# A change to a kernel

A Trainium2 kernel in raw Bass for eight cores. Each change is traced through the code before it is run; then its result is given, and at the end why.

## The inputs

From the reference program:

~~~python
kernel_name = 'mk_conv_preact_d2_conv_nchw8_758457'
_drawn_inputs = setup_inputs
def setup_inputs(seed: int = 0):
    np.random.seed(seed)
    _w = jnp.asarray
    def _rec_inputs():
        import jax
        import jax.numpy as jnp
        _gk = jax.random.key(seed)
        x = 1.508e-05 + 1 * jax.random.normal(jax.random.fold_in(_gk, 1), (8, 8, 1024, 1024), jnp.float32)
        return x
    x = _rec_inputs()
    def _L0_conv_setup():
        import jax, jax.numpy as jnp
        from jax import lax
        import numpy as np
        K = 13
        SIGMA = 6.0
        C = 8
        PAD = K // 2
        def _scipy_gaussian_kernel_2d(kernel_size: int, sigma: float) -> np.ndarray:
            radius = int(4.0 * sigma + 0.5)
            x = np.arange(-radius, radius + 1, dtype=np.float64)
            g1d = np.exp(-0.5 / (sigma * sigma) * x * x)
            g1d /= g1d.sum()
            delta = np.zeros(kernel_size, dtype=np.float64)
            delta[kernel_size // 2] = 1.0
            padded = np.pad(delta, radius, mode='symmetric')
            k1d = np.convolve(padded, g1d, mode='valid')
            k2d = np.outer(k1d, k1d)
            return k2d.astype(np.float32)
        key = jax.random.key(seed)
        x = jax.random.normal(key, (8, C, 1024, 1024), dtype=jnp.float32)
        k2d = _scipy_gaussian_kernel_2d(K, SIGMA)
        w = jnp.tile(jnp.asarray(k2d)[None, None], (C, 1, 1, 1))
        return {'x': x, 'w': w}
    _L0_conv_all = _L0_conv_setup()
    _L0_conv_in = {k: v for k, v in _L0_conv_all.items() if k in ('w', )}
    del _L0_conv_all
    def _L1_conv_setup():
        import jax, jax.numpy as jnp
        import numpy as np
        from jax import lax
        TEMPERATURE = 1.0
        def binarize(w, temperature=TEMPERATURE):
            replace = jnp.clip(w, -1.0, 1.0)
            mean = jnp.mean(jnp.abs(w), axis=(-1, -2, -3), keepdims=True)
            binary = jnp.sign(jnp.clip(w / max(temperature, 0.0), -1.0, 1.0))
            return (lax.stop_gradient(binary - replace) + replace) * mean
        key = jax.random.key(seed)
        k1, k2, k3 = jax.random.split(key, 3)
        x = jax.random.normal(k1, (16, 8, 1024, 1024), dtype=jnp.float32)
        weight = jax.random.normal(k2, (8, 8, 3, 3), dtype=jnp.float32)
        bias = jax.random.normal(k3, (8,), dtype=jnp.float32)
        return {'x': x, 'weight': weight, 'bias': bias}
    _L1_conv_all = _L1_conv_setup()
    _L1_conv_in = {k: v for k, v in _L1_conv_all.items() if k in ('weight', 'bias', )}
    del _L1_conv_all
    return {
        "x": x,
        "L0_conv_w": _L0_conv_in["w"],
        "L1_conv_weight": _L1_conv_in["weight"],
        "L1_conv_bias": _L1_conv_in["bias"],
    }
def setup_inputs(seed=0):
    import zlib
    import numpy as np
    out = dict(_drawn_inputs(seed))
    spreads = {}
    factors = {'L0_conv_w': 24.349}
    for name, (base, spread) in spreads.items():
        noise = np.random.default_rng([zlib.crc32(name.encode()), seed]).standard_normal(out[name].shape)
        drawn = base * np.exp(spread * noise) if base else spread * noise
        out[name] = jnp.asarray(drawn.astype(out[name].dtype))
    for name, factor in factors.items():
        out[name] = (out[name] * factor).astype(out[name].dtype)
    return out
~~~

## The kernel

This version passes the check below. Parts that the changes do not touch are left out, as marked.

~~~python
CORES, C, H, W = 8, 8, 1024, 1024
NCH = C
GROUP_CH = 2
NG = NCH // GROUP_CH
P = 128
K0, PAD0 = 13, 6
RB, CB = 16, 8
A_OUT, J_OUT = H // RB, W // CB
J_IN = J_OUT + 2
CH = CB // 2
P_HALF = RB * CH
SUB = 3
TRIPLES = A_OUT // SUB
A_IN = A_OUT + 1
PARTS = 4
SUM, ALT, BELOW, ABOVE = range(PARTS)
BLK_W = 3 * P
NB = 2 * BLK_W
TAP_SPLIT = (RB - PAD0) * CB
NW = PARTS * BLK_W
XCOLS = A_IN * J_IN
EDGE = (H * W - (A_IN - 2) * RB * (J_IN - 3) * CB) // P
P_T = 8
A_T = SUB * P_T
TILES = -(-TRIPLES // P_T)
CHUNKS = NCH * TILES
GROUP_CHUNKS = GROUP_CH * TILES
STEPS = PARTS * TILES
PIECES = 2 * TILES
PIECE_ROWS = [A_T // 2 * n for n in range(PIECES - 1)]
PIECE_ROWS += [(PIECE_ROWS[-1] + A_IN) // 2, A_IN]
PX = P_T * J_IN
PY = P_T * J_OUT
ROW_ORDER = (1, 2, 0)
NBN = 16
UNIT_STEPS = (1, 2, 3, 2) * 4
WEIGHT_STEP = (8, 5)
RING = 6
LEAD = PARTS
SIGNS_CHUNK = CHUNKS - GROUP_CHUNKS
GSCALE = 16.0
WSCALE = 1024.0
EPS = 1e-5
WIN, STEP = 16, 14
NWIN = (H - WIN) // STEP + 1
UNITS = -(-NWIN // 2)
UN = 8
FIRST_PIECES = ((slice(0, 1), slice(0, CB // 2)), (slice(0, 1), slice(CB // 2, CB)), (slice(1, 2), slice(0, CB)))
def build(nc, xb, edge, band, w0, centre, bias0, band1, band1_edge, w1, bias1, gmask, y1, y2):
    from contextlib import ExitStack
    import concourse.bass as bass
    from concourse import mybir
    F32, F16 = mybir.dt.float32, mybir.dt.float16
    ALU, ACT, AX = mybir.AluOpType, mybir.ActivationFunctionType, mybir.AxisListType
    RADD = bass.bass_isa.ReduceOp.add
    def after(engine, signal, count):
        if count > 0:
            engine.wait_ge(signal, count)
    with ExitStack() as ctx:
        def sb(name, shape, dt=F32):
            return ctx.enter_context(nc.sbuf_tensor(name, shape, dt))
        def sem(name):
            return ctx.enter_context(nc.semaphore(name))
        acc = ctx.enter_context(nc.psum_tensor("acc", [P, 8, 512], F32))
# ... lines 65 to 82 left out
            half_sum[:, 0:GROUP_CH * K0 * K0], yst[:, 0:(NCH - GROUP_CH) * K0 * K0])]
        xbn = sb("xbn", [P, (2 * NBN + 1) * 6])
        mv, wmax, bias_c = sb("mv", [P, 2]), sb("wmax", [P, C]), sb("bias_c", [P, NCH])
        pool_gate, dve_gate, act_gate = sb("pool_gate", [P, 4]), sb("dve_gate", [P, 1]), sb("act_gate", [P, 1])
        msum, vpart, vsum, dev, var, root, rroot, twice, rsig, sigma, total = [
            sb(n, [P, 1]) for n in ("msum", "vpart", "vsum", "dev", "var", "root", "rroot", "twice", "rsig", "sigma",
                                    "total")]
        mean, unmean, unmean2 = [sb(n, [P, NG]) for n in ("mean", "unmean", "unmean2")]
        gain = [sb(f"gain{s}", [P, 1]) for s in range(2)]
# ... lines 92 to 96 left out
        UC = 2 * W
        JP = J_OUT + 2
# ... lines 99 to 108 left out
        w1s = sb("w1s", [P, C * 9])
        wabs, oscale, bias_p = sb("wabs", [P, 1]), sb("oscale", [P, 1]), sb("bias_p", [P, 1])
        mask = sb("mask", [P, NG])
        part_sums, all_sums = sb("part_sums", [P, 2 * NCH]), sb("all_sums", [P, 2 * NCH])
        own, own_sums, moments = sb("own", [P, NCH]), sb("own_sums", [P, 2 * NCH]), sb("moments", [P, 2])
        sel = sb("sel", [P, NG])
        mean_x, mean_y, vr, rt, rrt, tw, rs, gain_y, shift_n = [
# ... lines 116 to 119 left out
        const_loaded, w0_first_loaded, w0_rest_loaded = [
            sem(n) for n in ("const_loaded", "w0_first_loaded", "w0_rest_loaded")]
        signs_loaded = sem("signs_loaded")
        gate_ready, act_gate_ready = sem("gate_ready"), sem("act_gate_ready")
        wmax_ready, dve_step = sem("wmax_ready"), sem("dve_step")
        part_mean_ready, mean_summed, mean_ready = sem("part_mean_ready"), sem("mean_summed"), sem("mean_ready")
        part_var_ready, var_summed = sem("part_var_ready"), sem("var_summed")
        var_ready, root_ready, gain_ready = sem("var_ready"), sem("root_ready"), sem("gain_ready")
        wgain_ready, centre_added, whi_ready, wlo_ready, weights_ready = (
            sem("wgain_ready"), sem("centre_added"), sem("whi_ready"), sem("wlo_ready"), sem("weights_ready"))
        mixed_ready, centred, last_centred, last_row_ready = (
            sem("mixed_ready"), sem("centred"), sem("last_centred"), sem("last_row_ready"))
        hi_ready, lo_ready = sem("hi_ready"), sem("lo_ready")
        side_ready = [sem(f"side_ready{r}") for r in range(RING)]
        part_done, half_sum_ready, half_alt_ready, shared_ready, rows_ready, squared = (
            sem("part_done"), sem("half_sum_ready"), sem("half_alt_ready"), sem("shared_ready"), sem("rows_ready"),
            sem("squared"))
        y_stored = [sem(f"y_stored{s}") for s in range(2)]
        yin_loaded = [sem(f"yin_loaded{s}") for s in range(UN)]
        signs_ready, sums_ready, sums_done = sem("signs_ready"), sem("sums_ready"), sem("sums_done")
# ... lines 140 to 146 left out
        def has_last_row(n):
            return n % TILES == TILES - 1
        def triples(n, part):
            q = min(P_T, TRIPLES - P_T * (n % TILES))
            return q + 1 if part in (BELOW, ABOVE) and has_last_row(n) else q
        def part_rows(t, q):
            return t.rearrange("p (a j) -> p a j", j=J_IN)[:, 0:q, :]
        def part_source(n, part):
            q = triples(n, part)
            if part in (SUM, ALT):
                return part_rows(mixed[:, part * PX:(part + 1) * PX], q)
            return x_rows(n, 1 if part == BELOW else 0, q)
        def x_rows(n, d, q):
            a = A_T * (n % TILES) + d
            return xv[n // TILES % 3][:, a:a + SUB * (q - 1) + 1:SUB, :]
        def y_rows(n, i, q):
            s = n % 2
            tile = yst[:, s * SUB * PY:(s + 1) * SUB * PY].rearrange("p (a j) -> p a j", j=J_OUT)
            return tile[:, i:i + SUB * (q - 1) + 1:SUB, :]
        def middle_rows(t, q):
            return t[:, 0:q * J_OUT].rearrange("p (a j) -> p a j", j=J_OUT)
        def sums(part, q):
            banks = acc[:, 2 * part:2 * part + 2, :].rearrange("p b (a j) -> p (b a) j", j=J_OUT)
            return banks[:, 0:q, :]
        def own_triples(n, i):
            return len(range(A_T * (n % TILES) + i, min(A_T * (n % TILES + 1), A_OUT), SUB))
        def piece_of(k, n):
            return piece_loaded[k % 3][n], 16 * (k // 3 + 1)
        def tile_stored(n):
            return y_stored[n % 2], 16 * (n // 2 + 1)
        def windows(u):
            return range(min(2, NWIN - 2 * u))
        def unit_added(u):
            return added[u % UN], u // UN + 1
        def unit_stored(u):
            twice = (u % 4 == 0) + (u == UNITS - 1)
            return stored[u % 4], 16 * (u // 4 + 1 + twice)
        block = ctx.enter_context(nc.Block())
        @block.sync
        def _(sp):
            def load_piece(k, n):
                cols = slice(PIECE_ROWS[n] * J_IN, PIECE_ROWS[n + 1] * J_IN)
                sp.dma_start(xs[k % 3][:, cols], xb[k, :, cols]).then_inc(piece_loaded[k % 3][n], 16)
            def load_w0(dst, k0, k1, loaded):
                sp.dma_start(dst, w0[k0:k1].partition_broadcast(P)).then_inc(loaded, 16)
            def load_band(k):
                after(sp, wlo_ready, k)
                sp.dma_start(bandf[:], band[k]).then_inc(band_loaded, 16)
            def load_edge(g):
                sp.dma_start(edges[g % 2], edge[g]).then_inc(edge_loaded[g % 2], 16)
            def stack_side(m):
                r = m % RING
                sp.wait_ge(hi_ready, m + 1)
                sp.dma_start(side[r][0:P_HALF], hi[r][0:P_HALF]).then_inc(side_ready[r], 16)
                sp.wait_ge(lo_ready, m + 1)
                sp.dma_start(side[r][P_HALF:P], lo[r][0:P_HALF]).then_inc(side_ready[r], 16)
            def store_tile(n):
                k, t = divmod(n, TILES)
                s, q = n % 2, RB * A_T * t
                a = min(A_T, A_OUT - A_T * t)
                tile = yst[:, s * SUB * PY:s * SUB * PY + a * J_OUT]
                sp.wait_ge(rows_ready, SUB * (n + 1))
                rows = y1[k:k + 1, q:q + RB * a, :].rearrange("k (a r) w -> (k r) a w", r=RB)
                rows = rows.rearrange("r a (c j) -> r c a j", c=CB)
                rows = rows.rearrange("r c a j -> (r c) a j")
                sp.dma_start(rows, tile.rearrange("p (a j) -> p a j", a=a)).then_inc(y_stored[s], 16)
            def load_unit(u):
                s = u % UN
                if u >= UN:
                    sp.wait_ge(*unit_added(u - UN))
                for w in windows(u):
                    q = STEP * (2 * u + w)
                    sp.dma_start(yin[s][:, w * W:(w + 1) * W],
                                 y1[:, q:q + WIN, :].rearrange("c q w -> q c w")).then_inc(yin_loaded[s], 16)
# ... lines 221 to 249 left out
            LEAD_U = 6
            FIRST_UNITS = [PARTS * CHUNKS - back for back in (6, 5, 3, 2)]
# ... lines 252 to 290 left out
        def _(pool):
            def mix(n, part):
                q = triples(n, ALT)
                one, two = {SUM: (1, 2), ALT: (2, 1), BELOW: (3, 1), ABOVE: (0, 2)}[part]
                if part == SUM:
                    k, t = divmod(n, TILES)
                    for i in range(2 * t, min(2 * t + 3, PIECES)):
                        pool.wait_ge(*piece_of(k, i))
                if part in (SUM, ALT):
                    after(pool, lo_ready, PARTS * (n - 1) + part + 1)
                else:
                    pool.wait_ge(mixed_ready, PARTS * n + part)
                nc.gpsimd.tensor_tensor(part_source(n, part)[:, 0:q, :], x_rows(n, one, q), x_rows(n, two, q),
                                        ALU.add if part == SUM else ALU.subtract).then_inc(mixed_ready, 1)
            def add_halves(n):
                q = triples(n, ALT)
                total = middle_rows(half_alt, q)
                pool.wait_ge(half_alt_ready, n + 1)
                nc.gpsimd.tensor_tensor(total, total, middle_rows(half_sum, q), ALU.add).then_inc(shared_ready, 1)
            def reduce_mean(g):
                pool.wait_ge(part_mean_ready, g + 1)
                nc.gpsimd.tensor_tensor(pool_gate[:, 0:1], pool_gate[:, 1:2], pool_gate[:, 2:3], ALU.add)
                nc.gpsimd.partition_all_reduce(msum[:], mv[:, 0:1], P, RADD).then_inc(mean_summed, 1)
            def reduce_var(g):
                pool.wait_ge(part_var_ready, g + 1)
                nc.gpsimd.tensor_tensor(pool_gate[:, 0:1], pool_gate[:, 1:2], pool_gate[:, 2:3], ALU.add)
                nc.gpsimd.partition_all_reduce(vsum[:], vpart[:], P, RADD).then_inc(var_summed, 1)
            nc.gpsimd.memset(pool_gate[:], 0.0).then_inc(gate_ready, 1)
            pool.wait_ge(gate_ready, 1)
            for n in range(CHUNKS):
                g, first = divmod(n, GROUP_CHUNKS)
                k, t = divmod(n, TILES)
                if first == 0 and g >= 1:
                    reduce_mean(g)
                mix(n, SUM)
                if n == 0:
                    mix(n, ALT)
                    reduce_mean(0)
                if first == 0:
                    reduce_var(g)
                    if n >= 2:
                        add_halves(n - 2)
                if n == 0:
                    mix(n, BELOW)
                if n >= 1:
                    mix(n, ALT)
                if n >= 1:
                    mix(n, BELOW)
                if n >= 2 and first:
                    add_halves(n - 2)
                mix(n, ABOVE)
            add_halves(CHUNKS - 2)
            add_halves(CHUNKS - 1)
            pool.wait_ge(sums_ready, 1)
            nc.gpsimd.partition_all_reduce(all_sums[:], part_sums[:], P, RADD).then_inc(sums_done, 1)
        @block.tensor
        def _(pe):
            for m in range(PARTS * CHUNKS):
                n, part = divmod(m, PARTS)
                k, r, q = n // TILES, m % RING, triples(n, part)
                if part == SUM:
                    after(pe, half_sum_ready, n)
                    pe.wait_ge(weights_ready, 4 * k + 1)
                elif part == ALT:
                    after(pe, half_alt_ready, n)
                    after(pe, rows_ready, SUB * (n - 1) + 1 if n >= 1 else 0)
                    pe.wait_ge(weights_ready, 4 * k + 4)
                elif n >= 1:
                    pe.wait_ge(rows_ready, SUB * (n - 1) + part)
                pe.wait_ge(lo_ready, m + 1)
                own = triples(n, ALT) if part == BELOW else q
                products = [(part, r, slice(a, min(a + 4, own))) for a in (0, 4)]
                if part == ABOVE and has_last_row(n):
                    products.append((BELOW, (m - 1) % RING, slice(q - 1, q)))
                for wt, srcs in ((whi, (hi, lo)), (wlo, (hi,))):
                    if part == SUM and wt is wlo:
                        pe.wait_ge(weights_ready, 4 * k + 3)
                    for j in range(2):
                        for src in srcs:
                            for of, ring, rows in products:
                                w = of * BLK_W + j * P
                                nc.tensor.matmul(sums(part, q)[:, rows, :], wt[k % 2][:, w:w + P],
                                                 part_rows(src[ring], q)[:, rows, j:j + J_OUT],
                                                 start=(j == 0 and wt is whi and src is hi and of == part), stop=False)
                pe.wait_ge(side_ready[r], 32 * (m // RING + 1))
                for wt in (whi, wlo):
                    for of, ring, rows in products[::-1]:
# ... lines 378 to 381 left out
                mm.then_inc(part_done, 1)
            pe.wait_ge(signs_ready, 1)
            pe.wait_ge(half_sum_ready, CHUNKS)
            pe.wait_ge(half_alt_ready, CHUNKS)
            pe.wait_ge(rows_ready, SUB * CHUNKS)
            def convolve(u, wins, halves=(0, 1), first_halves=False):
                for tap in (1, 0, 2):
                    wt = sign[:, tap * P:(tap + 1) * P]
                    if first_halves and tap != 1:
                        pe.wait_ge(first_split_ready, 1)
                    for win in wins:
                        for part in range(2):
                            src = u_parts[u % 4][:, win, part]
                            first, last = tap == 1 and part == 0, tap == 2 and part == 1
                            for half in halves:
                                if first_halves and tap == 1:
                                    pe.wait_ge((first_hi_ready, first_lo_ready)[part], half + 1)
                                out = acc[:, 4 * (u % 2) + 2 * win + half, :]
                                c0, c1 = 4 * half, 4 * half + 4
                                if tap == 0 and half == 0:
                                    nc.tensor.matmul(out[:, J_OUT:], wt, src[:, 0:3, 1:1 + J_OUT],
                                                     start=False, stop=False)
                                    mm = nc.tensor.matmul(out[:, 0:J_OUT], wt, src[:, CB - 1, 0:J_OUT],
                                                          start=False, stop=False)
                                elif tap == 2 and half == 1:
                                    nc.tensor.matmul(out[:, 0:3 * J_OUT], wt, src[:, 5:8, 1:1 + J_OUT],
                                                     start=False, stop=False)
                                    mm = nc.tensor.matmul(out[:, 3 * J_OUT:], wt, src[:, 0, 2:2 + J_OUT],
                                                          start=False, stop=last)
                                else:
                                    mm = nc.tensor.matmul(out, wt, src[:, c0 + tap - 1:c1 + tap - 1, 1:1 + J_OUT],
                                                          start=first, stop=last)
                return mm
            convolve(0, (0,), first_halves=True)
            pe.wait_ge(u_split_ready, 1)
            convolve(0, (1,)).then_inc(u_conv_done, 1)
            for u in range(1, UNITS):
                pe.wait_ge(u_split_ready, u + 1)
                if u >= 2:
                    pe.wait_ge(*unit_added(u - 2))
                if u + 1 < UNITS:
                    convolve(u, windows(u)).then_inc(u_conv_done, 1)
# ... lines 424 to 427 left out
        def _(act):
            def take_root(g):
                act.wait_ge(var_ready, g + 1)
                nc.scalar.activation(root[:], var[:], ACT.Sqrt).then_inc(root_ready, 1)
            def centre_sum(n):
                g = n // GROUP_CHUNKS
                act.wait_ge(mixed_ready, PARTS * n + SUM + 1)
                act.wait_ge(mean_ready, g + 1)
                src = part_source(n, SUM)
                nc.scalar.activation(src, src, ACT.Identity, bias=unmean2[:, g:g + 1]).then_inc(centred, 1)
            def centre_last_rows(n):
                k, g = n // TILES, n // GROUP_CHUNKS
                rows = xv[k % 3][:, A_IN - 2:A_IN, :]
                nc.scalar.activation(rows, rows, ACT.Identity, bias=unmean[:, g:g + 1]).then_inc(last_centred, 1)
                act.wait_ge(last_centred, k + 1)
# ... lines 443 to 455 left out
            def copy_half_sum(n):
                k, q = n // TILES, triples(n, SUM)
                act.wait_ge(part_done, PARTS * n + SUM + 1)
                if n >= 1:
                    act.wait_ge(shared_ready, n)
                    act.wait_ge(rows_ready, SUB * (n - 1) + 1)
                nc.scalar.activation(middle_rows(half_sum, q), sums(SUM, q), ACT.Identity, bias=level[:, k:k + 1],
                                     scale=half_scale[:, k:k + 1]).then_inc(half_sum_ready, 1)
            def copy_half_alt(n):
                k, q = n // TILES, triples(n, ALT)
                act.wait_ge(part_done, PARTS * n + ALT + 1)
                after(act, rows_ready, SUB * n)
                nc.scalar.activation(middle_rows(half_alt, q), sums(ALT, q), ACT.Identity,
                                     scale=half_scale[:, k:k + 1]).then_inc(half_alt_ready, 1)
            def finish_last_row(n):
                k, q = n // TILES, triples(n, ABOVE)
                act.wait_ge(part_done, PARTS * n + ABOVE + 1)
                act.wait_ge(rows_ready, SUB * n + 1)
                nc.scalar.activation(y_rows(n, 0, q)[:, q - 1, :], sums(ABOVE, q)[:, q - 1, :], ACT.Identity,
                                     bias=level[:, k:k + 1], scale=unscale[:, k:k + 1],
                                     accum_out=last_sum[:, k:k + 1]).then_inc(last_row_ready, 1)
            def square_rows(n, i):
                k, q, done = n // TILES, own_triples(n, i), SUB * n + ROW_ORDER.index(i)
                junk = square_buf[:, done % 2 * PY:done % 2 * PY + q * J_OUT].rearrange("p (a j) -> p a j", j=J_OUT)
                act.wait_ge(rows_ready, done + 1)
                after(act, squared, done - 1)
                nc.scalar.activation(junk, y_rows(n, i, q), ACT.Square, bias=unlevel[:, k:k + 1],
                                     accum_out=ysq[:, done:done + 1]).then_inc(squared, 1)
            def high_weights(k):
                act.wait_ge(wgain_ready, k + 1)
                act.wait_ge(centre_added, k + 1)
                after(act, part_done, STEPS * (k - 1))
                nc.scalar.activation(whi[k % 2][:, NB:], bandf[:], ACT.Identity,
                                     scale=wgain[k % 2][:]).then_inc(whi_ready, 1)
            act.wait_ge(act_gate_ready, 1)
            nc.scalar.activation(act_gate[:], act_gate[:], ACT.Sqrt)
            take_root(0)
# ... lines 493 to 497 left out
            for n in range(CHUNKS):
                k, t = divmod(n, TILES)
                g, tile = divmod(n, GROUP_CHUNKS)
                for part in range(PARTS):
# ... lines 502 to 517 left out
                        square_rows(n - 1, 1)
                        if has_last_row(n - 1):
                            finish_last_row(n - 1)
                    if part == ABOVE and tile == GROUP_CHUNKS - 2 and g + 1 < NG:
                        take_root(g + 1)
            square_rows(CHUNKS - 1, 1)
            square_rows(CHUNKS - 1, 2)
# ... lines 525 to 542 left out
            def first_high(u, ws, cs, ready):
                dst = u_parts[u][:, ws, 0, cs, 1:1 + J_OUT]
                src = yin[u].rearrange("p (w c j) -> p w c j", c=CB, j=J_OUT)[:, ws, cs]
                nc.scalar.activation(dst, src, ACT.Identity, bias=shift_n[:], scale=gain_y[:]).then_inc(ready, 1)
            def window_borders(u, w, lows, ready):
                dst = u_parts[u][:, w]
                act.wait_ge(first_lo_ready, lows)
                nc.scalar.activation(dst[:, :, CB - 1, 0:1], dst[:, :, 0, 1:2], ACT.Identity)
                nc.scalar.activation(dst[:, :, 0, J_OUT + 1:J_OUT + 2],
                                     dst[:, :, CB - 1, J_OUT:J_OUT + 1], ACT.Identity).then_inc(ready, 1)
            def borders(u):
                dst = u_parts[u % 4][:, 0:len(windows(u))]
                act.wait_ge(u_lo_ready, u)
                nc.scalar.activation(dst[:, :, :, CB - 1, 0:1], dst[:, :, :, 0, 1:2], ACT.Identity)
                nc.scalar.activation(dst[:, :, :, 0, J_OUT + 1:J_OUT + 2],
                                     dst[:, :, :, CB - 1, J_OUT:J_OUT + 1], ACT.Identity).then_inc(u_split_ready, 1)
# ... lines 559 to 573 left out
        def _(dve):
            steps = [0]
            def link(ins):
                steps[0] += 1
                ins.then_inc(dve_step, 1)
                dve.wait_ge(dve_step, steps[0])
            def x_stats(g, start, stop):
                for unit in range(start, stop):
                    c, n = divmod(unit, NBN)
                    k = GROUP_CH * g + c
                    a0, a1 = 1 + 4 * n, min(1 + 4 * (n + 1), A_IN - 1)
                    for i in range(PIECES):
                        if (a0 if n else 0) <= PIECE_ROWS[i] < a1:
                            dve.wait_ge(*piece_of(k, i))
                    last = nc.vector.bn_stats(xbn[:, unit * 6:(unit + 1) * 6], xv[k % 3][:, a0:a1, 1:J_IN - 2])
                    if unit == GROUP_CH * NBN - 1:
                        link(last)
            def edge_stats(g):
                dve.wait_ge(edge_loaded[g % 2], 16 * (g // 2 + 1))
                nc.vector.bn_stats(xbn[:, 2 * NBN * 6:], edges[g % 2])
            def x_mean_parts(g):
                nc.vector.memset(dve_gate[:], 0.0)
                nc.vector.bn_aggr(mv[:], xbn[:]).then_inc(part_mean_ready, 1)
            def x_var_parts(g):
                dve.wait_ge(mean_summed, g + 1)
                link(nc.vector.scalar_tensor_tensor(out=dev[:], in0=msum[:], scalar=1.0 / P, in1=mv[:, 0:1],
                                                    op0=ALU.mult, op1=ALU.subtract))
                nc.vector.scalar_tensor_tensor(out=vpart[:], in0=dev[:], scalar=dev[:], in1=mv[:, 1:2],
                                               op0=ALU.mult, op1=ALU.add).then_inc(part_var_ready, 1)
                nc.vector.tensor_scalar(unmean2[:, g:g + 1], msum[:], -2.0 / P, None, ALU.mult)
                nc.vector.tensor_scalar(unmean[:, g:g + 1], msum[:], -1.0 / P, None, ALU.mult)
                nc.vector.tensor_scalar(mean[:, g:g + 1], msum[:], 1.0 / P, None, ALU.mult).then_inc(mean_ready, 1)
                dve.wait_ge(mean_ready, g + 1)
            def x_gain(g):
                dve.wait_ge(var_summed, g + 1)
                nc.vector.tensor_scalar(var[:], vsum[:], 1.0 / P, EPS, ALU.mult, ALU.add).then_inc(var_ready, 1)
                dve.wait_ge(root_ready, g + 1)
                link(nc.vector.reciprocal(rroot[:], root[:]))
                link(nc.vector.scalar_tensor_tensor(out=twice[:], in0=var[:], scalar=rroot[:], in1=root[:],
                                                    op0=ALU.mult, op1=ALU.add))
                nc.vector.tensor_scalar(sigma[:], twice[:], 0.5, None, ALU.mult)
                link(nc.vector.reciprocal(rsig[:], twice[:]))
                nc.vector.tensor_scalar(gain[g % 2][:], rsig[:], 2.0 * GSCALE, None, ALU.mult).then_inc(gain_ready, 1)
                dve.wait_ge(gain_ready, g + 1)
            def largest_weight(src, k0, k1, loaded):
                dve.wait_ge(loaded, 16)
                nc.vector.tensor_reduce(wmax[:, k0:k1], src, AX.X, ALU.max,
                                        apply_absolute_value=True).then_inc(wmax_ready, 1)
            def weight_scale(k):
                g = k // GROUP_CH
                link(nc.vector.tensor_scalar(total[:], wmax[:, k:k + 1], sigma[:], 1.0 / WSCALE, ALU.add, ALU.mult))
                nc.vector.reciprocal(wgain[k % 2][:], total[:]).then_inc(wgain_ready, 1)
                nc.vector.tensor_tensor(level[:, k:k + 1], mean[:, g:g + 1], bias_c[:, k:k + 1], ALU.add)
                for scale, factor in ((unscale, 1.0), (half_scale, 0.5), (half_unscale, -0.5)):
                    nc.vector.tensor_scalar(scale[:, k:k + 1], total[:], factor / GSCALE, None, ALU.mult)
                nc.vector.scalar_tensor_tensor(out=unlevel[:, k:k + 1], in0=mean[:, g:g + 1], scalar=-1.0,
                                               in1=bias_c[:, k:k + 1], op0=ALU.mult, op1=ALU.subtract)
                dve.wait_ge(wgain_ready, k + 1)
            def add_centre(k):
                dve.wait_ge(band_loaded, 16 * (k + 1))
                bands = bandf[:].rearrange("p (t b o) -> p t b o", t=2, b=3)
                taps = ctr[:].rearrange("p (b o) -> p b o", b=2)
                for part, cols in ((ABOVE, slice(0, TAP_SPLIT)), (BELOW, slice(TAP_SPLIT, P))):
                    f = bands[:, part - BELOW, 0:2, cols]
                    last = nc.vector.scalar_tensor_tensor(out=f, in0=taps[:, :, cols], scalar=sigma[:], in1=f,
                                                          op0=ALU.mult, op1=ALU.add)
                last.then_inc(centre_added, 1)
            def low_weights(k):
                dve.wait_ge(whi_ready, k + 1)
                nc.vector.scalar_tensor_tensor(out=wlo[k % 2][:, NB:], in0=bandf[:], scalar=wgain[k % 2][:],
                                               in1=whi[k % 2][:, NB:], op0=ALU.mult,
                                               op1=ALU.subtract).then_inc(wlo_ready, 1)
            def mix_weights(k, wt, ready):
                dve.wait_ge(ready, k + 1)
                for part, op in ((SUM, ALU.add), (ALT, ALU.subtract)):
                    t0, t1, out = [wt[k % 2][:, i * BLK_W:(i + 1) * BLK_W] for i in (ABOVE, BELOW, part)]
                    nc.vector.tensor_tensor(out, t0, t1, op).then_inc(weights_ready, 1)
            def low_half(m):
                n, part = divmod(m, PARTS)
                g, q = n // GROUP_CHUNKS, triples(n, part)
                dve.wait_ge(hi_ready, m + 1)
                nc.vector.scalar_tensor_tensor(out=part_rows(lo[m % RING], q), in0=part_source(n, part),
                                               scalar=gain[g % 2][:], in1=part_rows(hi[m % RING], q), op0=ALU.mult,
                                               op1=ALU.subtract).then_inc(lo_ready, 1)
            def finish_rows(n, i, part, scale, rest):
                k, q, done = n // TILES, triples(n, ALT), SUB * n + ROW_ORDER.index(i)
                dve.wait_ge(part_done, PARTS * n + part + 1)
                nc.vector.scalar_tensor_tensor(out=y_rows(n, i, q), in0=sums(part, q), scalar=scale[:, k:k + 1],
                                               in1=middle_rows(rest, q), op0=ALU.mult, op1=ALU.add,
                                               accum_out=ysum[:, done:done + 1]).then_inc(rows_ready, 1)
            def finish_middle(n):
                dve.wait_ge(half_alt_ready, n + 1)
                if n >= 2:
                    dve.wait_ge(squared, SUB * (n - 1))
                    dve.wait_ge(*tile_stored(n - 2))
                finish_rows(n, 1, ALT, half_unscale, half_sum)
            def finish_outer(n, i, part):
                dve.wait_ge(shared_ready, n + 1)
                if part == ABOVE and has_last_row(n):
                    dve.wait_ge(last_row_ready, n // TILES + 1)
                finish_rows(n, i, part, unscale, half_alt)
            def prepare_signs():
                dve.wait_ge(signs_loaded, 16 * 5)
                for raw, plus in ((b1f, pos), (edge1[:], edge_pos[:])):
                    link(nc.vector.tensor_scalar(plus, raw, 0.0, None, ALU.is_gt))
                    link(nc.vector.tensor_scalar(raw, raw, 0.0, None, ALU.is_lt))
                nc.vector.tensor_tensor(edge_pos[:], edge_pos[:], edge1[:], ALU.subtract)
                link(nc.vector.tensor_tensor(sign[:], pos, b1f, ALU.subtract))
                rows = sign[:].rearrange("p (t r c) -> p t r c", t=3, r=WIN)[:, :, 0:WIN:WIN - 1, :]
                nc.vector.tensor_tensor(rows, rows, edge_pos[:].rearrange("p (t r c) -> p t r c", t=3, r=2), ALU.add)
                link(nc.vector.tensor_reduce(wabs[:], w1s[:], AX.X, ALU.add, apply_absolute_value=True))
                nc.vector.tensor_scalar(oscale[:], wabs[:], 1.0 / (C * 9 * GSCALE), None, ALU.mult).then_inc(signs_ready, 1)
            def own_group():
                for c in range(GROUP_CH):
                    nc.vector.tensor_scalar(own[:, c::GROUP_CH], mask[:], 1.0 / (GROUP_CH * H * W), None, ALU.mult)
                link(nc.vector.tensor_tensor(sel[:], mean[:], mask[:], ALU.mult))
                link(nc.vector.tensor_reduce(mean_x[:], sel[:], AX.X, ALU.add))
                link(nc.vector.tensor_tensor(mean_x[:], mean_x[:], bias_p[:], ALU.add))
            def tables():
                dve.wait_ge(rows_ready, SUB * CHUNKS)
                link(nc.vector.tensor_reduce(part_sums[:, 0:NCH], ysum[:].rearrange("p (k t) -> p k t", k=NCH), AX.X,
                                             ALU.add))
                link(nc.vector.tensor_tensor(part_sums[:, 0:NCH], part_sums[:, 0:NCH], last_sum[:], ALU.add))
                link(nc.vector.scalar_tensor_tensor(out=part_sums[:, 0:NCH], in0=unlevel[:], scalar=float(A_OUT * J_OUT),
                                                    in1=part_sums[:, 0:NCH], op0=ALU.mult, op1=ALU.add))
                dve.wait_ge(squared, SUB * CHUNKS)
                nc.vector.tensor_reduce(part_sums[:, NCH:], ysq[:].rearrange("p (k t) -> p k t", k=NCH), AX.X,
                                        ALU.add).then_inc(sums_ready, 1)
                dve.wait_ge(sums_done, 1)
                for half in range(2):
                    cols = slice(half * NCH, (half + 1) * NCH)
                    last = nc.vector.tensor_tensor(own_sums[:, cols], all_sums[:, cols], own[:], ALU.mult)
                link(last)
                link(nc.vector.tensor_reduce(moments[:], own_sums[:].rearrange("p (h c) -> p h c", h=2), AX.X, ALU.add))
                link(nc.vector.scalar_tensor_tensor(out=vr[:], in0=moments[:, 0:1], scalar=moments[:, 0:1],
                                                    in1=moments[:, 1:2], op0=ALU.mult, op1=ALU.subtract))
                nc.vector.tensor_scalar(vr[:], vr[:], 0.0, -EPS, ALU.min, ALU.add).then_inc(vr_ready, 1)
                nc.vector.tensor_scalar(mean_y[:], moments[:, 0:1], mean_x[:], None, ALU.add)
                dve.wait_ge(rt_ready, 1)
# ... lines 713 to 717 left out
                nc.vector.tensor_scalar(shift_n[:], mean_y[:], rs[:], 2.0 * GSCALE, ALU.mult,
                                        ALU.mult).then_inc(tables_ready, 1)
            def low_windows(u, ws, cs, ready):
                src = u_nrm[u % 2].rearrange("p (w c j) -> p w c j", w=2, c=CB)[:, ws, cs]
                dst = u_parts[u % 4]
                nc.vector.tensor_tensor(dst[:, ws, 1, cs, 1:1 + J_OUT], src, dst[:, ws, 0, cs, 1:1 + J_OUT],
                                        ALU.subtract).then_inc(ready, 1)
            def normalise_windows(u, ws):
                cols = slice(ws.start * W, ws.stop * W)
                link(nc.vector.tensor_scalar(u_nrm[u][:, cols], yin[u][:, cols], gain_y[:], shift_n[:],
                                             ALU.mult, ALU.add))
            def u_low_half(u):
                dve.wait_ge(u_hi_ready, u)
                low_windows(u, slice(0, len(windows(u))), slice(0, CB), u_lo_ready)
            def add_banks(u, b0, b1):
                cols = slice(b0 * W // 2, b1 * W // 2)
                bank = 4 * (u % 2)
                nc.vector.scalar_tensor_tensor(
                    out=yout[u % 4][:, cols], in0=acc[:, bank + b0:bank + b1, :].rearrange("p b e -> p (b e)"),
                    scalar=oscale[:], in1=yin[u % UN][:, cols], op0=ALU.mult, op1=ALU.add).then_inc(added[u % UN], 1)
            nc.vector.memset(act_gate[:], 1.0).then_inc(act_gate_ready, 1)
            x_stats(0, 0, NBN)
            edge_stats(0)
# ... lines 741 to 758 left out
            for n in range(CHUNKS):
                k, t = divmod(n, TILES)
                g, tile = divmod(n, GROUP_CHUNKS)
                for part in range(PARTS):
# ... lines 763 to 771 left out
                    if g + 1 < NG:
# ... lines 773 to 777 left out
                        if tile == GROUP_CHUNKS - 2:
                            if part == SUM:
                                x_mean_parts(g + 1)
                            if part == BELOW:
                                x_var_parts(g + 1)
                            if part == ABOVE:
                                x_gain(g + 1)
                    if k + 1 < NCH:
                        if m % STEPS == WEIGHT_STEP[(k + 1) % GROUP_CH]:
# ... lines 787 to 823 left out
def layouts(x, w0, w1, bias):
# ... lines 825 to 830 left out
    y0, y1, x0, x1 = PAD0, PAD0 + H, PAD0, PAD0 + W
# ... lines 832 to 834 left out
    half, r, c4, part, bj, ro, co = np.meshgrid(*[np.arange(n) for n in (2, RB, CH, 2, 3, RB, CB)], indexing="ij")
# ... lines 836 to 852 left out
    return {
        "xb": blocks.reshape(CORES, NCH, P, XCOLS), "edge": edge.reshape(CORES, NG, P, GROUP_CH * EDGE),
        "band": band, "w0": w0.reshape(C, K0 * K0), "centre": centre,
        "bias0": np.tile(bias, (P, 1)), "band1": band1.reshape(P, 3 * P), "band1_edge": band1_edge.reshape(P, 3 * 2 * C),
        "w1": np.tile(w1.reshape(C, C * 9), (WIN, 1)), "bias1": np.tile(bias.reshape(C, 1), (WIN, 1)),
        "gmask": gmask,
    }
def kernel(x, L0_conv_w, L1_conv_weight, L1_conv_bias):
# ... lines 861 to 868 left out
    for name, a in laid.items():
        for core in range(CORES):
            in_maps[core]["in_" + name] = np.ascontiguousarray(a[core] if name in split else a)
        one = in_maps[0]["in_" + name]
        args.append(nc.dram_tensor("in_" + name, one.shape, mybir.dt.from_np(one.dtype), kind="ExternalInput").ap())
    F32 = mybir.dt.float32
    y1 = nc.dram_tensor("y1", (C, H, W), F32, kind="Internal").ap()
    y2 = nc.dram_tensor("y2", (H, C, W), F32, kind="ExternalOutput").ap()
# ... lines 877 to 881 left out
~~~

## The check

Each version is built for the chip and then run in the instruction-level simulator with its race detector on. The run must end, and the outputs must be finite and agree with the reference within bounds. A version can fail by a data race, a semaphore race, a deadlock, NaN or inf, wrong values, a read of memory that it has not written, or a refusal by the build. The simulator fills memory that was never written with NaN and refuses most reads of bytes that still belong to an earlier tile.

## Change 1, to the kernel above

~~~diff
--- before.py
+++ after.py
@@ -48,11 +48,9 @@
 FIRST_PIECES = ((slice(0, 1), slice(0, CB // 2)), (slice(0, 1), slice(CB // 2, CB)), (slice(1, 2), slice(0, CB)))
 def build(nc, xb, edge, band, w0, centre, bias0, band1, band1_edge, w1, bias1, gmask, y1, y2):
     from contextlib import ExitStack
-    import concourse.bass as bass
     from concourse import mybir
     F32, F16 = mybir.dt.float32, mybir.dt.float16
     ALU, ACT, AX = mybir.AluOpType, mybir.ActivationFunctionType, mybir.AxisListType
-    RADD = bass.bass_isa.ReduceOp.add
     def after(engine, signal, count):
         if count > 0:
             engine.wait_ge(signal, count)
@@ -83,9 +81,10 @@
             half_sum[:, 0:GROUP_CH * K0 * K0], yst[:, 0:(NCH - GROUP_CH) * K0 * K0])]
         xbn = sb("xbn", [P, (2 * NBN + 1) * 6])
         mv, wmax, bias_c = sb("mv", [P, 2]), sb("wmax", [P, C]), sb("bias_c", [P, NCH])
-        pool_gate, dve_gate, act_gate = sb("pool_gate", [P, 4]), sb("dve_gate", [P, 1]), sb("act_gate", [P, 1])
-        msum, vpart, vsum, dev, var, root, rroot, twice, rsig, sigma, total = [
-            sb(n, [P, 1]) for n in ("msum", "vpart", "vsum", "dev", "var", "root", "rroot", "twice", "rsig", "sigma",
+        average = sb("average", [P, P])
+        act_gate = sb("act_gate", [P, 1])
+        vpart, dev, var, root, rroot, twice, rsig, sigma, total = [
+            sb(n, [P, 1]) for n in ("vpart", "dev", "var", "root", "rroot", "twice", "rsig", "sigma",
                                     "total")]
         mean, unmean, unmean2 = [sb(n, [P, NG]) for n in ("mean", "unmean", "unmean2")]
         gain = [sb(f"gain{s}", [P, 1]) for s in range(2)]
@@ -109,7 +108,7 @@
         w1s = sb("w1s", [P, C * 9])
         wabs, oscale, bias_p = sb("wabs", [P, 1]), sb("oscale", [P, 1]), sb("bias_p", [P, 1])
         mask = sb("mask", [P, NG])
-        part_sums, all_sums = sb("part_sums", [P, 2 * NCH]), sb("all_sums", [P, 2 * NCH])
+        part_sums = sb("part_sums", [P, 2 * NCH])
         own, own_sums, moments = sb("own", [P, NCH]), sb("own_sums", [P, 2 * NCH]), sb("moments", [P, 2])
         sel = sb("sel", [P, NG])
         mean_x, mean_y, vr, rt, rrt, tw, rs, gain_y, shift_n = [
@@ -120,7 +119,7 @@
         const_loaded, w0_first_loaded, w0_rest_loaded = [
             sem(n) for n in ("const_loaded", "w0_first_loaded", "w0_rest_loaded")]
         signs_loaded = sem("signs_loaded")
-        gate_ready, act_gate_ready = sem("gate_ready"), sem("act_gate_ready")
+        average_ready, act_gate_ready = sem("average_ready"), sem("act_gate_ready")
         wmax_ready, dve_step = sem("wmax_ready"), sem("dve_step")
         part_mean_ready, mean_summed, mean_ready = sem("part_mean_ready"), sem("mean_summed"), sem("mean_ready")
         part_var_ready, var_summed = sem("part_var_ready"), sem("var_summed")
@@ -168,6 +167,11 @@
         def sums(part, q):
             banks = acc[:, 2 * part:2 * part + 2, :].rearrange("p b (a j) -> p (b a) j", j=J_OUT)
             return banks[:, 0:q, :]
+        mean_of_all = acc[:, 2 * BELOW, 0:1]
+        var_of_all = acc[:, 2 * ABOVE, 0:1]
+        mean_sums = acc[:, 2 * ABOVE + 1, 0:2 * NCH]
+        def stats_chunk(n):
+            return n % GROUP_CHUNKS == GROUP_CHUNKS - 2 and n // GROUP_CHUNKS + 1 < NG
         def own_triples(n, i):
             return len(range(A_T * (n % TILES) + i, min(A_T * (n % TILES + 1), A_OUT), SUB))
         def piece_of(k, n):
@@ -307,47 +311,38 @@
                 total = middle_rows(half_alt, q)
                 pool.wait_ge(half_alt_ready, n + 1)
                 nc.gpsimd.tensor_tensor(total, total, middle_rows(half_sum, q), ALU.add).then_inc(shared_ready, 1)
-            def reduce_mean(g):
-                pool.wait_ge(part_mean_ready, g + 1)
-                nc.gpsimd.tensor_tensor(pool_gate[:, 0:1], pool_gate[:, 1:2], pool_gate[:, 2:3], ALU.add)
-                nc.gpsimd.partition_all_reduce(msum[:], mv[:, 0:1], P, RADD).then_inc(mean_summed, 1)
-            def reduce_var(g):
-                pool.wait_ge(part_var_ready, g + 1)
-                nc.gpsimd.tensor_tensor(pool_gate[:, 0:1], pool_gate[:, 1:2], pool_gate[:, 2:3], ALU.add)
-                nc.gpsimd.partition_all_reduce(vsum[:], vpart[:], P, RADD).then_inc(var_summed, 1)
-            nc.gpsimd.memset(pool_gate[:], 0.0).then_inc(gate_ready, 1)
-            pool.wait_ge(gate_ready, 1)
+            nc.gpsimd.memset(average[:], 1.0 / P).then_inc(average_ready, 1)
             for n in range(CHUNKS):
-                g, first = divmod(n, GROUP_CHUNKS)
-                k, t = divmod(n, TILES)
-                if first == 0 and g >= 1:
-                    reduce_mean(g)
                 mix(n, SUM)
-                if n == 0:
-                    mix(n, ALT)
-                    reduce_mean(0)
-                if first == 0:
-                    reduce_var(g)
-                    if n >= 2:
-                        add_halves(n - 2)
-                if n == 0:
-                    mix(n, BELOW)
-                if n >= 1:
-                    mix(n, ALT)
-                if n >= 1:
-                    mix(n, BELOW)
-                if n >= 2 and first:
+                mix(n, ALT)
+                if n % GROUP_CHUNKS == 0:
+                    pool.wait_ge(part_mean_ready, n // GROUP_CHUNKS + 1)
+                mix(n, BELOW)
+                if n >= 2:
                     add_halves(n - 2)
                 mix(n, ABOVE)
             add_halves(CHUNKS - 2)
             add_halves(CHUNKS - 1)
-            pool.wait_ge(sums_ready, 1)
-            nc.gpsimd.partition_all_reduce(all_sums[:], part_sums[:], P, RADD).then_inc(sums_done, 1)
         @block.tensor
         def _(pe):
+            def average_means(g):
+                pe.wait_ge(part_mean_ready, g + 1)
+                nc.tensor.matmul(mean_of_all, average[:], mv[:, 0:1], start=True, stop=True).then_inc(mean_summed, 1)
+            def average_vars(g):
+                pe.wait_ge(part_var_ready, g + 1)
+                nc.tensor.matmul(var_of_all, average[:], vpart[:], start=True, stop=True).then_inc(var_summed, 1)
+            pe.wait_ge(average_ready, 1)
+            average_means(0)
+            average_vars(0)
             for m in range(PARTS * CHUNKS):
                 n, part = divmod(m, PARTS)
                 k, r, q = n // TILES, m % RING, triples(n, part)
+                if stats_chunk(n) and part == ALT:
+                    pe.wait_ge(rows_ready, SUB * (n - 1) + BELOW)
+                    average_means(n // GROUP_CHUNKS + 1)
+                if stats_chunk(n) and part == BELOW:
+                    pe.wait_ge(rows_ready, SUB * n)
+                    average_vars(n // GROUP_CHUNKS + 1)
                 if part == SUM:
                     after(pe, half_sum_ready, n)
                     pe.wait_ge(weights_ready, 4 * k + 1)
@@ -357,6 +352,10 @@
                     pe.wait_ge(weights_ready, 4 * k + 4)
                 elif n >= 1:
                     pe.wait_ge(rows_ready, SUB * (n - 1) + part)
+                if part == BELOW and (n == 0 or stats_chunk(n)):
+                    pe.wait_ge(mean_ready, (n + GROUP_CHUNKS - 1) // GROUP_CHUNKS + 1)
+                if part == ABOVE and (n == 0 or stats_chunk(n)):
+                    pe.wait_ge(var_ready, (n + GROUP_CHUNKS - 1) // GROUP_CHUNKS + 1)
                 pe.wait_ge(lo_ready, m + 1)
                 own = triples(n, ALT) if part == BELOW else q
                 products = [(part, r, slice(a, min(a + 4, own))) for a in (0, 4)]
@@ -384,6 +383,8 @@
             pe.wait_ge(half_sum_ready, CHUNKS)
             pe.wait_ge(half_alt_ready, CHUNKS)
             pe.wait_ge(rows_ready, SUB * CHUNKS)
+            pe.wait_ge(sums_ready, 1)
+            nc.tensor.matmul(mean_sums, average[:], part_sums[:], start=True, stop=True).then_inc(sums_done, 1)
             def convolve(u, wins, halves=(0, 1), first_halves=False):
                 for tap in (1, 0, 2):
                     wt = sign[:, tap * P:(tap + 1) * P]
@@ -518,7 +519,7 @@
                         square_rows(n - 1, 1)
                         if has_last_row(n - 1):
                             finish_last_row(n - 1)
-                    if part == ABOVE and tile == GROUP_CHUNKS - 2 and g + 1 < NG:
+                    if part == BELOW and tile == GROUP_CHUNKS - 2 and g + 1 < NG:
                         take_root(g + 1)
             square_rows(CHUNKS - 1, 1)
             square_rows(CHUNKS - 1, 2)
@@ -592,21 +593,19 @@
                 dve.wait_ge(edge_loaded[g % 2], 16 * (g // 2 + 1))
                 nc.vector.bn_stats(xbn[:, 2 * NBN * 6:], edges[g % 2])
             def x_mean_parts(g):
-                nc.vector.memset(dve_gate[:], 0.0)
                 nc.vector.bn_aggr(mv[:], xbn[:]).then_inc(part_mean_ready, 1)
             def x_var_parts(g):
                 dve.wait_ge(mean_summed, g + 1)
-                link(nc.vector.scalar_tensor_tensor(out=dev[:], in0=msum[:], scalar=1.0 / P, in1=mv[:, 0:1],
-                                                    op0=ALU.mult, op1=ALU.subtract))
+                link(nc.vector.tensor_tensor(dev[:], mean_of_all, mv[:, 0:1], ALU.subtract))
                 nc.vector.scalar_tensor_tensor(out=vpart[:], in0=dev[:], scalar=dev[:], in1=mv[:, 1:2],
                                                op0=ALU.mult, op1=ALU.add).then_inc(part_var_ready, 1)
-                nc.vector.tensor_scalar(unmean2[:, g:g + 1], msum[:], -2.0 / P, None, ALU.mult)
-                nc.vector.tensor_scalar(unmean[:, g:g + 1], msum[:], -1.0 / P, None, ALU.mult)
-                nc.vector.tensor_scalar(mean[:, g:g + 1], msum[:], 1.0 / P, None, ALU.mult).then_inc(mean_ready, 1)
+                nc.vector.tensor_scalar(unmean2[:, g:g + 1], mean_of_all, -2.0, None, ALU.mult)
+                nc.vector.tensor_scalar(unmean[:, g:g + 1], mean_of_all, -1.0, None, ALU.mult)
+                nc.vector.tensor_scalar(mean[:, g:g + 1], mean_of_all, 1.0, None, ALU.mult).then_inc(mean_ready, 1)
                 dve.wait_ge(mean_ready, g + 1)
             def x_gain(g):
                 dve.wait_ge(var_summed, g + 1)
-                nc.vector.tensor_scalar(var[:], vsum[:], 1.0 / P, EPS, ALU.mult, ALU.add).then_inc(var_ready, 1)
+                nc.vector.tensor_scalar(var[:], var_of_all, 1.0, EPS, ALU.mult, ALU.add).then_inc(var_ready, 1)
                 dve.wait_ge(root_ready, g + 1)
                 link(nc.vector.reciprocal(rroot[:], root[:]))
                 link(nc.vector.scalar_tensor_tensor(out=twice[:], in0=var[:], scalar=rroot[:], in1=root[:],
@@ -685,7 +684,7 @@
                 nc.vector.tensor_scalar(oscale[:], wabs[:], 1.0 / (C * 9 * GSCALE), None, ALU.mult).then_inc(signs_ready, 1)
             def own_group():
                 for c in range(GROUP_CH):
-                    nc.vector.tensor_scalar(own[:, c::GROUP_CH], mask[:], 1.0 / (GROUP_CH * H * W), None, ALU.mult)
+                    nc.vector.tensor_scalar(own[:, c::GROUP_CH], mask[:], float(P) / (GROUP_CH * H * W), None, ALU.mult)
                 link(nc.vector.tensor_tensor(sel[:], mean[:], mask[:], ALU.mult))
                 link(nc.vector.tensor_reduce(mean_x[:], sel[:], AX.X, ALU.add))
                 link(nc.vector.tensor_tensor(mean_x[:], mean_x[:], bias_p[:], ALU.add))
@@ -702,7 +701,7 @@
                 dve.wait_ge(sums_done, 1)
                 for half in range(2):
                     cols = slice(half * NCH, (half + 1) * NCH)
-                    last = nc.vector.tensor_tensor(own_sums[:, cols], all_sums[:, cols], own[:], ALU.mult)
+                    last = nc.vector.tensor_tensor(own_sums[:, cols], mean_sums[:, cols], own[:], ALU.mult)
                 link(last)
                 link(nc.vector.tensor_reduce(moments[:], own_sums[:].rearrange("p (h c) -> p h c", h=2), AX.X, ALU.add))
                 link(nc.vector.scalar_tensor_tensor(out=vr[:], in0=moments[:, 0:1], scalar=moments[:, 0:1],
@@ -778,9 +777,9 @@
                         if tile == GROUP_CHUNKS - 2:
                             if part == SUM:
                                 x_mean_parts(g + 1)
+                            if part == ALT:
+                                x_var_parts(g + 1)
                             if part == BELOW:
-                                x_var_parts(g + 1)
-                            if part == ABOVE:
                                 x_gain(g + 1)
                     if k + 1 < NCH:
                         if m % STEPS == WEIGHT_STEP[(k + 1) % GROUP_CH]:
~~~

### Trace

1. The diff in order.
 - The `RADD` import goes.
 - `average` [128,128] fp32 is added. `pool_gate`, `dve_gate`, `msum`, `vsum` and `all_sums` go.
 - `gate_ready` becomes `average_ready`.
 - `mean_of_all` is bank 4 column 0, `var_of_all` bank 6 column 0, `mean_sums` bank 7 columns 0 to 15. `stats_chunk` is new.
 - Pool loses three all-reduces and its gates, and gains the memset of `average` and one `part_mean_ready` wait.
 - PE gains `average_means`, `average_vars`, two waits before BELOW and ABOVE, and a final matmul.
 - ACT takes the root at BELOW instead of ABOVE.
 - DVE reads PSUM in place of `msum`, `vsum` and `all_sums`, with changed factors. `x_var_parts` moves to ALT and `x_gain` to BELOW.

2. Constants. A_OUT = 64, TRIPLES = 21, TILES = 3, CHUNKS = 24, GROUP_CHUNKS = 6, NG = 4. `stats_chunk` holds for n = 4, 10 and 16, which feed groups 1, 2 and 3. Group 0 comes from the two calls before the loop. That makes four increments each of `mean_summed` and `var_summed`, matching the DVE waits `g + 1` for g = 0..3.

3. Operands. `average`, `mv`, `vpart` and `part_sums` are all fp32 in SBUF with 128 partitions. Outputs are [128,1], [128,1] and [128,16], each inside one bank. `tensor_tensor(dev[:], mean_of_all, mv[:, 0:1], ...)` has one PSUM tensor input, and so does the `own_sums` product, which respects the limit of one that the Trainium skill's PSUM page gives. Pool touches no PSUM.

4. Values. With every weight at 1/128, the matmul yields the mean on every partition. The old factors 1/P, -1/P, -2/P become 1, -1, -2. `var` was vsum/P + EPS and is now the average + EPS. `own` grows by P, and `mean_sums` is the old `all_sums`/P. The products agree. Each accumulation is a single `start=True` matmul, so no old data enters.

5. Who writes first? `average` is filled by Pool's `memset(...).then_inc(average_ready, 1)`, and PE waits for 1 before its first use. `mv` is covered by `part_mean_ready`, `vpart` by `part_var_ready`, `part_sums` by `sums_ready`. The first half of `part_sums` is linked before the second half's increment.

6. Does bank 4 still hold unread rows when the mean matmul lands? At n = 4, before ALT, PE waits `rows_ready` >= 3·3+2 = 11. Increments within a chunk follow ROW_ORDER (1,2,0), that is ALT, BELOW, ABOVE, so 11 says BELOW of chunk 3 has been read. Bank 6 before BELOW waits `rows_ready` >= 12, so ABOVE of chunk 3 is read too. ACT reads banks 6 and 7 only in `finish_last_row`, for n % 3 = 2; chunk 3 is not one, and chunk 2's is held by `last_row_ready` before its ABOVE rows count. For n = 10 and 16 the preceding chunks are 9 and 15, the same case.

7. Does PE overwrite a statistic before DVE reads it? BELOW waits `mean_ready` >= (n+5)//6+1: n = 0 gives 1, n = 4 gives 2, n = 10 gives 3, n = 16 gives 4. The increment is on the last of four reads of bank 4; DVE is strict FIFO and `dev` was linked. ABOVE waits `var_ready` with the same numbers, set by the sole read of bank 6. At chunks 4, 10 and 16 PE writes banks 2 and 3 (ALT) between the two matmuls, and banks 4 and 5 (BELOW) between the variance matmul and ABOVE, so no two engines meet in a bank over a statistic there.

8. Does `start=True` on bank 4 or 6 spoil a sum? It clears the bank's bits, but the previous group there is finished, and the next BELOW or ABOVE group starts both its banks with `start` on its first product. Accumulation stays intact.

9. Can `mv` or `vpart` be rewritten under the matmul? `x_mean_parts(g+1)` comes long after DVE's own wait on `mean_summed` g+1, and the next `vpart` write follows the `var_summed` wait in `x_gain(g)`. Both close.

10. Deadlock at the start. PE needs `part_mean_ready` 1 and `part_var_ready` 1, from DVE statistics that need only loads. DVE then needs `mean_summed` and `var_summed`, which PE gives before any chunk, and the root from `take_root(0)`, which ACT runs first. Pool's mixes SUM and ALT of chunk 0 need pieces only. No cycle.

11. Deadlock at chunk 4. DVE at SUM raises `part_mean_ready` 2; at ALT it waits for `mean_summed` 2, which needs PE past SUM of chunk 4 and `rows_ready` 11; at BELOW it waits for `var_summed` 2, which needs PE past ALT and `rows_ready` 12. So DVE must issue chunk 3's BELOW rows before its ALT statistics and chunk 3's ABOVE rows before its BELOW statistics. The finish calls sit in lines left out just ahead of the statistics; their place is not printed. What those finishes need can be traced: `shared_ready` 4 is Pool's `add_halves(3)` in iteration 5, which needs `lo_ready` 18, reachable with LEAD = 4 well before. Pool's new wait falls at n = 6, needs `part_mean_ready` 2 and blocks only `add_halves(4)` onward, which the statistics of chunk 4 do not need. ACT's `take_root(1)` at BELOW meets `x_gain(1)` at BELOW. No printed line closes a cycle.

12. Pool's in-place `mix(n, BELOW)` overwrites x. SUM and ALT write `mixed`, so they may precede the statistics. At n = 0, 6, 12 and 18 the wait `part_mean_ready` >= 1..4 stands before BELOW, and its increment follows `bn_aggr`, after every `bn_stats` of that group. Removing the variance reduction frees no reader of x, since variance comes from `mv`.

13. The removed `memset(dve_gate...)` stood before `bn_aggr`. Is a read-after-write exposed? The last of the 32 units is linked, which also covers `edge_stats` where it is issued earlier, as `edge_stats(0)` is. For later groups its place is left out. The memset carried no semaphore, so its loss removes no formal ordering, though the VectorE page of the Trainium skill counts one intervening op as protection on silicon.

14. Earlier `x_gain`: does it overwrite `sigma` still needed? At n = 4 it moves from m % 12 = 7 to 6. Weight work for k = 2 begins at step 8, and k = 1's began at step 5 of channel 0. `gain[1]` for group 1 is first used at chunk 6.

15. The end. `mean_sums` is written after `rows_ready` 72 and `sums_ready`, so bank 7 is drained. `convolve(0)` uses banks 0 to 3; bank 7 is reached at u = 1, behind `u_split_ready`, which depends on the tables DVE computes from bank 7. Ordered.

16. SBUF grows by roughly 400 bytes per partition; the total cannot be formed from what is printed.

17. Weighing. Values, banks and counts close. The riskiest new access is `average_means` into bank 4 in mid-stream, closed by `rows_ready` >= 3(n-1)+2 before and `mean_ready` after. The remaining doubt is the unseen placement of DVE's finishes (a hang) and of the later `edge_stats`. The forecast is a pass.

Verdict before the run: it passes the check (chance of passing: 77 in 100).

### Result

The version passed the check. It also gave the right result on a Trainium2 chip.

## Why change 1 passed

A near version failed with a data race:

~~~text
RaceCondition: Single-core race (core 0)
WRITE(x0) without proper synchronization with prior op READ(x0) which is DVE instruction #2, but this WRITE is only synchronized with DVE instructions through #0.
Prior Instruction I-5566 : DVE BNStats wait:S[piece_loaded0_0]>=16 out=[dt.float32@xbn_set:[[198, 128], [1, 6]]] in=[dt.float32@x0_set+131:[[8450, 128], [130, 4], [1, 127]]] 
Current Instruction I-760 :  PL TensorTensor wait:S[mixed_ready]>=2 out=[dt.float32@x0_set+130:[[8450, 128], [390, 8], [1, 130]]] in=[dt.float32@x0_set+390:[[8450, 128], [390, 8], [1, 130]], dt.float32@x0_set+130:[[8450, 128], [390, 8], [1, 130]]] op=AluOpType.subtract  update:S[mixed_ready]++1
~~~

From that version to this one:

~~~diff
--- before.py
+++ after.py
@@ -316,4 +316,6 @@
                 mix(n, SUM)
                 mix(n, ALT)
+                if n % GROUP_CHUNKS == 0:
+                    pool.wait_ge(part_mean_ready, n // GROUP_CHUNKS + 1)
                 mix(n, BELOW)
                 if n >= 2:
@@ -518,5 +520,5 @@
                         if has_last_row(n - 1):
                             finish_last_row(n - 1)
-                    if part == ALT and tile == GROUP_CHUNKS - 2 and g + 1 < NG:
+                    if part == BELOW and tile == GROUP_CHUNKS - 2 and g + 1 < NG:
                         take_root(g + 1)
             square_rows(CHUNKS - 1, 1)
~~~

The easiest break was Pool's in-place `mix(n, BELOW)`. It overwrites rows of x that DVE's `bn_stats` reads. `reduce_mean` used to stand on Pool before that mix and began with `pool.wait_ge(part_mean_ready, g + 1)`; moving the reduction to PE takes that wait off Pool. The `mixed_ready` wait inside `mix` counts Pool's own work only.

The new code puts back `pool.wait_ge(part_mean_ready, n // GROUP_CHUNKS + 1)` before BELOW at n = 0, 6, 12 and 18. `part_mean_ready` rises on `bn_aggr`, which follows every `bn_stats` of the group in DVE's order, the last of the 32 units being linked.

The near version lacks these two lines. Its message names the pair: I-760, a Pool subtract writing `x0` from element 130 behind `mixed_ready` >= 2 (BELOW of chunk 0), against I-5566, the BNStats reading `x0` from element 131. The deciding rule, from the message, is that a write must be ordered after another engine's earlier read of the same bytes.

The near diff also moves `take_root` from ALT to BELOW on ACT; the message does not concern it. The message shows the race for group 0 only.

The trace in hindsight. The forecast was right. Step 12 decided it: it found the in-place mix, listed n = 0, 6, 12, 18 with counts 1 to 4, and tied them to `bn_aggr`. No conclusion is false, but two sentences are loose: in step 10 `part_var_ready` 1 needs more than loads, since `x_var_parts(0)` first waits for PE's `mean_summed` 1, and in step 11 Pool's new wait at n = 6 also holds `mix(6, BELOW)`, which stands before `add_halves(4)`. Step 11 left the place of DVE's finish calls open, and step 13 that of the later `edge_stats`; both rested on left-out lines. The pass settles that no hang or reported race follows in the simulator, and the chip run gave the right result. Step 16 could not form the space total; the build accepted it.

To carry over. When a reduction moves from one engine to another, list what its wait also protected on the old engine, such as a later in-place write over the data the statistics read, and check that a wait still stands before that write.
